# A change to a kernel

A Trainium2 kernel in Tile for eight cores. Each change is traced through the code before it is run; then its result is given, and at the end why.

## The inputs

From the reference program:

~~~python
kernel_name = 'mk_xattn_ffn_d1_seqx_r4_4917d7'
~~~

The reference program's inputs, by name, type and shape, before any split over the cores:

~~~text
x: bfloat16 [16, 256, 256]
ctx_768: bfloat16 [16, 256, 192]
L0_xattn_w_q: bfloat16 [256, 1024]
L0_xattn_w_k: bfloat16 [192, 1024]
L0_xattn_w_v: bfloat16 [192, 1024]
L0_xattn_w_o: bfloat16 [1024, 256]
L0_xattn_b_o: bfloat16 [256]
L0_ffn_router_w: bfloat16 [256, 8]
L0_ffn_router_b: bfloat16 [8]
L0_ffn_w1: bfloat16 [8, 256, 1024]
L0_ffn_b1: bfloat16 [8, 1024]
L0_ffn_w2: bfloat16 [8, 1024, 256]
L0_ffn_b2: bfloat16 [8, 256]
~~~

## The kernel

This version passes the check below. Lines that stand in the diff are not repeated here, as marked.

~~~python
import concourse.bass as bass
from concourse import mybir
from concourse.alu_op_type import AluOpType as A
from concourse.bass import IndirectOffsetOnAxis
AF = mybir.ActivationFunctionType
AX = mybir.AxisListType
BF = mybir.dt.bfloat16
F32 = mybir.dt.float32
U32 = mybir.dt.uint32
# ... lines 10 to 17 stand in the diff
        "ctx_768": (CORES, None, None),
        "L0_ffn_w1": (CORES, None, None),
        "L0_ffn_b1": (CORES, None),
        "L0_ffn_w2": (CORES, None, None),
        "L0_ffn_b2": (CORES, None),
    }
def kernel(tc, ins, outs):
    nc = tc.nc
    out = outs[0]
    V, S, P, T = nc.vector, nc.scalar, nc.gpsimd, nc.tensor
    with (
        tc.sbuf_pool(name="const", bufs=1) as cp,
        tc.sbuf_pool(name="work", bufs=2) as wp,
        tc.sbuf_pool(name="prob", bufs=3) as pp,
        tc.psum_pool(name="ps_s", bufs=2) as ps_s,
        tc.psum_pool(name="ps_o", bufs=2) as ps_o,
# ... lines 34 to 126 stand in the diff
        xT = cp.tile([128, 2, 512], BF, name="xT")
        pc = ps_m.tile([128, 1024], BF, name="pc", tag="m")
        for k in range(2):
# ... lines 130 to 337 stand in the diff
~~~

## The check

Each version is built for the chip and then run in the instruction-level simulator with its race detector on. The run must end, and the outputs must be finite and agree with the reference within bounds. A version can fail by a data race, a semaphore race, a deadlock, NaN or inf, wrong values, a read of memory that it has not written, or a refusal by the build. The simulator fills memory that was never written with NaN and refuses most reads of bytes that still belong to an earlier tile. Tile gives a tile its slot at its first write; tiles of one tag take their slots in the order in which the code first writes them, while other ready work may be reordered; a deadlock over slots is found when the kernel is built.

## Change 1, to the kernel above

~~~diff
--- before.py
+++ after.py
@@ -10,8 +10,10 @@
 CORES = ("core_a", "core_b", "hbm")
 NT = 4
 NSL = 5
-CAP = 640
+ROW = 272
 EPS = 1e-5
+BIG = 65536.0
+CR = 1.5 * 2.0 ** 30
 def input_shard_spec():
     return {
         "x": (CORES, None, None),
@@ -34,93 +36,92 @@
         tc.psum_pool(name="ps_m", bufs=2) as ps_m,
         tc.tile_pool(name="dram", bufs=1, space=bass.MemoryType.DRAM) as dp,
     ):
-        ctx = cp.tile([128, NT, 192], BF, name="ctx")
-        nc.sync.dma_start(out=ctx[:], in_=ins["ctx_768"].rearrange("b (t p) d -> p (b t) d", p=128))
-        xt = cp.tile([128, NT, 256], BF, name="xt")
-        nc.scalar.dma_start(out=xt[:], in_=ins["x"].rearrange("b (t p) d -> p (b t) d", p=128))
-        wk0 = cp.tile([128, 1024], BF, name="wk0")
-        wk1 = cp.tile([64, 1024], BF, name="wk1")
-        wv0 = cp.tile([128, 1024], BF, name="wv0")
-        wv1 = cp.tile([64, 1024], BF, name="wv1")
-        wq = cp.tile([128, 2, 1024], BF, name="wq")
-        wo = cp.tile([128, 8, 256], BF, name="wo")
-        w1 = cp.tile([128, 2, 1024], BF, name="w1")
-        w2 = cp.tile([128, 8, 256], BF, name="w2")
-        nc.sync.dma_start(out=wk0[:], in_=ins["L0_xattn_w_k"][0:128, :])
-        nc.sync.dma_start(out=wk1[:], in_=ins["L0_xattn_w_k"][128:192, :])
-        nc.scalar.dma_start(out=wq[:], in_=ins["L0_xattn_w_q"].rearrange("(k p) n -> p k n", p=128))
-        nc.sync.dma_start(out=wv0[:], in_=ins["L0_xattn_w_v"][0:128, :])
-        nc.sync.dma_start(out=wv1[:], in_=ins["L0_xattn_w_v"][128:192, :])
-        bo = cp.tile([128, 256], BF, name="bo")
-        nc.sync.dma_start(out=bo[:], in_=ins["L0_xattn_b_o"][None, :].broadcast_to([128, 256]))
-        nc.sync.dma_start(out=wo[:], in_=ins["L0_xattn_w_o"].rearrange("(k p) n -> p k n", p=128))
-        rw = cp.tile([128, 2, 8], BF, name="rw")
-        nc.sync.dma_start(out=rw[:], in_=ins["L0_ffn_router_w"].rearrange("(k p) n -> p k n", p=128))
-        rb = cp.tile([128, 8], BF, name="rb")
-        nc.sync.dma_start(out=rb[:], in_=ins["L0_ffn_router_b"][None, :].broadcast_to([128, 8]))
-        b1 = cp.tile([128, 8], BF, name="b1")
-        nc.sync.dma_start(out=b1[:], in_=ins["L0_ffn_b1"].rearrange("o (m p) -> p (o m)", p=128))
-        b2 = cp.tile([1, 256], BF, name="b2")
-        nc.sync.dma_start(out=b2[:], in_=ins["L0_ffn_b2"][:, :])
-        nc.sync.dma_start(out=w1[:], in_=ins["L0_ffn_w1"].rearrange("o (k p) n -> p (o k) n", p=128))
-        nc.sync.dma_start(out=w2[:], in_=ins["L0_ffn_w2"].rearrange("o (k p) n -> p (o k) n", p=128))
+        pid = V.partition_id()
+        S.preload_act_table_set("natural_log_exp_and_others")
+        def load(eng, name, shape, src, dt=BF):
+            t = cp.tile(shape, dt, name=name)
+            eng.dma_start(out=t[:], in_=src)
+            return t
         onesb = cp.tile([128, 128], BF, name="onesb")
         P.memset(onesb[:], 1.0)
         ident = cp.tile([128, 128], BF, name="ident")
         P.affine_select(out=ident[:], in_=onesb[:], pattern=[[-1, 128]], compare_op=A.is_equal,
                         fill=0.0, base=0, channel_multiplier=1)
-        mhalf = cp.tile([128, NT], F32, name="mhalf")
-        P.memset(mhalf[:], -0.5)
-        zero = cp.tile([128, 8192], BF, name="zero")
-        P.memset(zero[:], 0.0)
+        ctx = load(nc.sync, "ctx", [128, NT, 192], ins["ctx_768"].rearrange("b (t p) d -> p (b t) d", p=128))
+        xt = load(nc.scalar, "xt", [128, NT, 256], ins["x"].rearrange("b (t p) d -> p (b t) d", p=128))
+        wk_src = ins["L0_xattn_w_k"].rearrange("(k p) n -> p k n", p=96)
+        wv_src = ins["L0_xattn_w_v"].rearrange("(k p) n -> p k n", p=96)
+        wq_src = ins["L0_xattn_w_q"].rearrange("(k p) n -> p k n", p=128)
+        wk, wv, wq = [], [], []
+        for h in range(2):
+            c = slice(h * 512, (h + 1) * 512)
+            wk.append(load(nc.sync, f"wk{h}", [96, 2, 512], wk_src[:, :, c]))
+            wq.append(load(nc.scalar if h == 0 else nc.sync, f"wq{h}", [128, 2, 512], wq_src[:, :, c]))
+            wv.append(load(nc.sync, f"wv{h}", [96, 2, 512], wv_src[:, :, c]))
+        bo = load(nc.sync, "bo", [128, 256], ins["L0_xattn_b_o"][None, :].broadcast_to([128, 256]))
+        rw = load(nc.sync, "rw", [128, 2, 8], ins["L0_ffn_router_w"].rearrange("(k p) n -> p k n", p=128))
+        rb = load(nc.sync, "rb", [128, 8], ins["L0_ffn_router_b"][None, :].broadcast_to([128, 8]))
+        wo = load(nc.sync, "wo", [128, 8, 256], ins["L0_xattn_w_o"].rearrange("(k p) n -> p k n", p=128))
+        b1 = load(nc.sync, "b1", [128, 8], ins["L0_ffn_b1"].rearrange("o (m p) -> p (o m)", p=128))
+        b2 = load(nc.sync, "b2", [1, 256], ins["L0_ffn_b2"][:, :])
+        w1 = load(nc.sync, "w1", [128, 2, 1024], ins["L0_ffn_w1"].rearrange("o (k p) n -> p (o k) n", p=128))
+        w2 = load(nc.sync, "w2", [128, 8, 256], ins["L0_ffn_w2"].rearrange("o (k p) n -> p (o k) n", p=128))
+        def konst(name, shape, dt, pattern, base, cm):
+            t = cp.tile(shape, dt, name=name)
+            P.iota(t[:], pattern=pattern, base=base, channel_multiplier=cm, allow_small_or_imprecise_dtypes=True)
+            return t
+        identf = cp.tile([128, 128], F32, name="identf")
+        P.tensor_copy(identf[:], ident[:])
+        xb = cp.tile([128, NT, 256], F32, name="xb")
+        P.tensor_tensor(xb[:], xt[:], bo[:, None, :].broadcast_to([128, NT, 256]), A.add)
         mones = cp.tile([128, 128], BF, name="mones")
         P.memset(mones[:], -1.0)
         ntri = cp.tile([128, 128], BF, name="ntri")
         P.affine_select(out=ntri[:], in_=mones[:], pattern=[[-1, 128]], compare_op=A.is_gt,
                         fill=0.0, base=0, channel_multiplier=1)
-        iota1 = cp.tile([128, 128], BF, name="iota1")
-        P.iota(iota1[:], pattern=[[1, 128]], base=1, channel_multiplier=0, allow_small_or_imprecise_dtypes=True)
-        iota5 = cp.tile([128, NSL], F32, name="iota5")
-        P.iota(iota5[:], pattern=[[1, NSL]], base=0, channel_multiplier=0, allow_small_or_imprecise_dtypes=True)
-        thr = cp.tile([128, 4], F32, name="thr")
-        P.iota(thr[:], pattern=[[128, 4]], base=128, channel_multiplier=0, allow_small_or_imprecise_dtypes=True)
-        kinds = cp.tile([128, 32, 5], F32, name="kinds")
-        P.iota(kinds[:, :, 0:1], pattern=[[1, 32], [0, 1]], base=0, channel_multiplier=0, allow_small_or_imprecise_dtypes=True)
-        P.iota(kinds[:, :, 1:2], pattern=[[0, 32], [0, 1]], base=0, channel_multiplier=1, allow_small_or_imprecise_dtypes=True)
-        P.memset(kinds[:, :, 2:3], 1.0)
+        P.affine_select(out=ntri[:], in_=ntri[:], pattern=[[-1, 128]], compare_op=A.not_equal,
+                        fill=-BIG, base=0, channel_multiplier=1)
+        iota1 = konst("iota1", [128, 128], BF, [[1, 128]], 1, 0)
+        iotac = konst("iotac", [128, NSL], F32, [[128, NSL]], int(CR), 0)
+        kinds = cp.tile([128, 32, 2], F32, name="kinds")
+        for b in range(2):
+            P.iota(kinds[:].rearrange("p (r b j) k -> p r b j k", b=2, j=2)[:, :, b, :, 0], pattern=[[256, 8], [128, 2]],
+                   base=b * 2048 - 8192, channel_multiplier=0, allow_small_or_imprecise_dtypes=True)
+        P.iota(kinds[:, :, 1], pattern=[[0, 32]], base=0, channel_multiplier=1, allow_small_or_imprecise_dtypes=True)
         ones32 = cp.tile([128, 32], F32, name="ones32")
         P.memset(ones32[:], 1.0)
-        Yb = dp.tile([4096, 256], BF, name="Yb")
-        nc.gpsimd.dma_start(out=Yb[:].rearrange("(p f) d -> p (f d)", p=128), in_=zero[:])
-        xs = cp.tile([128, NSL, 256], BF, name="xs")
+        xs = cp.tile([128, NSL, ROW], BF, name="xs")
         P.memset(xs[:], 0.0)
         b1f = cp.tile([128, 8], F32, name="b1f")
         P.tensor_copy(b1f[:], b1[:])
-        xb = cp.tile([128, NT, 256], F32, name="xb")
-        P.tensor_tensor(xb[:], xt[:], bo[:, None, :].broadcast_to([128, NT, 256]), A.add)
-        def layernorm(src, j, st):
-            V.bn_stats(st[:, j, 0:6], src)
-        cT0 = cp.tile([128, 512], BF, name="cT0")
-        cT1 = cp.tile([64, 512], BF, name="cT1")
+        zero = cp.tile([128, 2048], BF, name="zero")
+        P.memset(zero[:], 0.0)
+        Yb = dp.tile([4096, 256], BF, name="Yb")
+        for i in range(4):
+            nc.gpsimd.dma_start(out=Yb[i * 1024:(i + 1) * 1024, :].rearrange("(p f) d -> p (f d)", p=128), in_=zero[:])
+        epst = cp.tile([128, 1], F32, name="epst")
+        P.memset(epst[:], EPS)
+        cT = cp.tile([96, 2, 512], BF, name="cT")
         pc = ps_m.tile([128, 1024], BF, name="pc", tag="m")
-        for j in range(NT):
-            T.transpose(pc[:, j * 128:(j + 1) * 128], ctx[:, j, 0:128], ident[:])
-        for j in range(NT):
-            T.transpose(pc[0:64, 512 + j * 128:512 + (j + 1) * 128], ctx[:, j, 128:192], ident[:])
-        V.tensor_copy(cT0[:], pc[:, 0:512])
-        S.copy(cT1[:], pc[0:64, 512:1024])
-        def ln_stats(src, nm):
-            st = cp.tile([128, NT, 6], F32, name="st" + nm)
-            mv = cp.tile([128, NT, 2], F32, name="mv" + nm)
+        for k in range(2):
             for j in range(NT):
-                V.bn_stats(st[:, j, :], src[:, j, :])
-                V.bn_aggr(mv[:, j, :], st[:, j, :])
-            ve = cp.tile([128, NT], F32, name="ve" + nm)
-            V.tensor_scalar(ve[:], mv[:, :, 1], EPS, None, A.add)
-            rs = cp.tile([128, NT], F32, name="rs" + nm)
-            P.tensor_tensor(rs[:], ve[:], mhalf[:], A.pow)
+                T.transpose(pc[0:96, k * 512 + j * 128:k * 512 + (j + 1) * 128], ctx[:, j, k * 96:(k + 1) * 96], ident[:])
+        S.copy(cT[:, 0, :], pc[0:96, 0:512])
+        S.copy(cT[:, 1, :], pc[0:96, 512:1024])
+        def ln_stats(src, js, nm):
+            n = len(js)
+            st = cp.tile([128, n, 6], F32, name="st" + nm)
+            mv = cp.tile([128, n, 2], F32, name="mv" + nm)
+            for i, j in enumerate(js):
+                V.bn_stats(st[:, i, :], src[:, j, :])
+            for i, j in enumerate(js):
+                V.bn_aggr(mv[:, i, :], st[:, i, :])
+            lv = cp.tile([128, n], F32, name="lv" + nm)
+            S.activation(lv[:], mv[:, :, 1], AF.Ln, bias=epst[:])
+            rs = cp.tile([128, n], F32, name="rs" + nm)
+            S.activation(rs[:], lv[:], AF.Exp, scale=-0.5)
             return mv, rs
-        mv, rs = ln_stats(xt, "1")
+        mv, rs = ln_stats(xt, range(NT), "1")
         xh = cp.tile([128, NT, 256], BF, name="xh")
         for j in range(NT):
             V.tensor_scalar(xh[:, j, :], xt[:, j, :], mv[:, j, 0:1], rs[:, j:j + 1], A.subtract, A.mult)
@@ -130,208 +131,210 @@
             for j in range(NT):
                 T.transpose(pc[:, k * 512 + j * 128:k * 512 + (j + 1) * 128], xh[:, j, k * 128:(k + 1) * 128], ident[:])
         V.tensor_copy(xT[:].rearrange("p a b -> p (a b)"), pc[:])
-        kT = cp.tile([128, 8, 512], BF, name="kT")
-        qT = cp.tile([128, 8, 512], BF, name="qT")
         vv = cp.tile([128, NT, 1024], BF, name="vv")
         aT = cp.tile([128, 8, 512], BF, name="aT")
-        def proj_qk(hp):
-            c = slice(hp * 128, (hp + 1) * 128)
-            pk = ps_m.tile([128, 512], F32, name="pk", tag="m")
-            T.matmul(pk[:], wk0[:, c], cT0[:], start=True, stop=False)
-            T.matmul(pk[:], wk1[:, c], cT1[:], start=False, stop=True)
-            V.tensor_copy(kT[:, hp, :], pk[:])
-            pq = ps_m.tile([128, 512], F32, name="pq", tag="m")
-            T.matmul(pq[:], wq[:, 0, c], xT[:, 0, :], start=True, stop=False)
-            T.matmul(pq[:], wq[:, 1, c], xT[:, 1, :], start=False, stop=True)
-            V.tensor_copy(qT[:, hp, :], pq[:])
-        def proj_v(j, half):
+        sums = cp.tile([128, 16, 256], F32, name="sums")
+        def proj_qk(b, hp):
+            h, c = hp // 4, slice((hp % 4) * 128, (hp % 4 + 1) * 128)
+            t = slice(b * 256, (b + 1) * 256)
+            pk = ps_m.tile([128, 2, 256], F32, name="pk", tag="m")
+            for k in range(2):
+                T.matmul(pk[:, 0, :], wk[h][:, k, c], cT[:, k, t], start=(k == 0), stop=(k == 1))
+            for k in range(2):
+                T.matmul(pk[:, 1, :], wq[h][:, k, c], xT[:, k, t], start=(k == 0), stop=(k == 1))
+            kq = pp.tile([128, 2, 256], BF, name="kq")
+            V.tensor_copy(kq[:], pk[:])
+            return kq
+        def proj_v(j, h):
             pv = ps_m.tile([128, 512], F32, name="pv", tag="m")
             t = slice(j * 128, (j + 1) * 128)
-            c = slice(half * 512, (half + 1) * 512)
-            T.matmul(pv[:], cT0[:, t], wv0[:, c], start=True, stop=False)
-            T.matmul(pv[:], cT1[:, t], wv1[:, c], start=False, stop=True)
-            S.copy(vv[:, j, c], pv[:])
-        def scores(hp, b):
+            for k in range(2):
+                T.matmul(pv[:], cT[:, k, t], wv[h][:, k, :], start=(k == 0), stop=(k == 1))
+            V.tensor_copy(vv[:, j, h * 512:(h + 1) * 512], pv[:])
+        def scores(kq):
             ps = ps_s.tile([128, 2, 2, 256], F32, name="ps", tag="s")
             for kt in range(2):
                 for h in range(2):
-                    T.matmul(ps[:, h, kt, :], kT[h * 64:(h + 1) * 64, hp, b * 256 + kt * 128:b * 256 + (kt + 1) * 128],
-                             qT[h * 64:(h + 1) * 64, hp, b * 256:(b + 1) * 256], start=True, stop=True)
+                    r = slice(h * 64, (h + 1) * 64)
+                    T.matmul(ps[:, h, kt, :], kq[r, 0, kt * 128:(kt + 1) * 128], kq[r, 1, :], start=True, stop=True)
             pT = pp.tile([128, 2, 2, 256], BF, name="pT")
             S.activation(pT[:].rearrange("p a b c -> p (a b c)"), ps[:].rearrange("p a b c -> p (a b c)"), AF.Exp, scale=0.125)
             return pT
-        def attnv(hp, b, pT):
+        def attnv(b, hp, pT):
             po = ps_o.tile([128, 2, 256], F32, name="po", tag="o")
+            for kt in range(2):
+                for h in range(2):
+                    T.matmul(po[h * 64:(h + 1) * 64, 1, :], onesb[:, 0:64], pT[:, h, kt, :],
+                             start=(kt == 0), stop=(kt == 1))
             for kt in range(2):
                 for h in range(2):
                     c = (2 * hp + h) * 64
                     T.matmul(po[h * 64:(h + 1) * 64, 0, :], vv[:, 2 * b + kt, c:c + 64], pT[:, h, kt, :],
                              start=(kt == 0), stop=(kt == 1))
-            for kt in range(2):
-                for h in range(2):
-                    T.matmul(po[h * 64:(h + 1) * 64, 1, :], onesb[:, 0:64], pT[:, h, kt, :],
-                             start=(kt == 0), stop=(kt == 1))
+            ls = wp.tile([128, 256], F32, name="ls")
+            S.activation(ls[:], po[:, 1, :], AF.Ln)
             rc = wp.tile([128, 256], F32, name="rc")
-            V.reciprocal(rc[:], po[:, 1, :])
+            S.activation(rc[:], ls[:], AF.Exp, scale=-1.0)
+            V.tensor_copy(sums[:, b * 8 + hp, :], po[:, 1, :])
             V.tensor_tensor(aT[:, hp, b * 256:(b + 1) * 256], po[:, 0, :], rc[:], A.mult)
-        proj_qk(0)
-        prev = None
-        for hp in range(8):
-            for b in range(2):
-                pT = scores(hp, b)
-                if hp == 0:
-                    for j in (2 * b, 2 * b + 1):
-                        proj_v(j, 0)
-                if hp == 2:
-                    for j in (2 * b, 2 * b + 1):
-                        proj_v(j, 1)
-                if b == 0 and hp < 7:
-                    proj_qk(hp + 1)
-                if prev is not None:
-                    attnv(*prev)
-                prev = (hp, b, pT)
-        attnv(*prev)
         x2 = cp.tile([128, NT, 256], F32, name="x2")
-        for j in range(NT):
+        hx = cp.tile([128, NT, ROW], BF, name="hx")
+        wc = cp.tile([128, 2, 8], F32, name="wc")
+        def router_weights():
+            pb = ps_m.tile([128, 8], F32, name="pb", tag="m")
+            for k in range(2):
+                T.matmul(pb[:], onesb[:], rw[:, k, :], start=(k == 0), stop=(k == 1))
+            wbar = cp.tile([128, 8], F32, name="wbar")
+            V.tensor_copy(wbar[:], pb[:])
+            for k in range(2):
+                V.scalar_tensor_tensor(wc[:, k, :], wbar[:], -1.0 / 256, rw[:, k, :], A.mult, A.add)
+        def w_o(j):
             pw = ps_m.tile([128, 256], F32, name="pw", tag="m")
             for hp in range(8):
                 T.matmul(pw[:], aT[:, hp, j * 128:(j + 1) * 128], wo[:, hp, :], start=(hp == 0), stop=(hp == 7))
             V.tensor_tensor(x2[:, j, :], pw[:], xb[:, j, :], A.add)
-        mv, rs = ln_stats(x2, "2")
-        hi = cp.tile([128, NT, 256], BF, name="hi")
-        lo = cp.tile([128, NT, 256], BF, name="lo")
-        for j in range(NT):
-            xl = wp.tile([128, 256], F32, name="xl")
-            V.tensor_scalar(xl[:], x2[:, j, :], mv[:, j, 0:1], rs[:, j:j + 1], A.subtract, A.mult)
-            V.tensor_copy(hi[:, j, :], xl[:])
-            V.tensor_tensor(lo[:, j, :], xl[:], hi[:, j, :], A.subtract)
-        xlT = cp.tile([128, 2, 2, 512], BF, name="xlT")
-        for i, src in enumerate((hi, lo)):
-            pc = ps_m.tile([128, 1024], BF, name="pc", tag="m")
-            for k in range(2):
-                for j in range(NT):
-                    T.transpose(pc[:, k * 512 + j * 128:k * 512 + (j + 1) * 128], src[:, j, k * 128:(k + 1) * 128], ident[:])
-            (V.tensor_copy if i == 0 else S.copy)(xlT[:, i].rearrange("p a b -> p (a b)"), pc[:])
-        pl = ps_o.tile([128, NT, 8], F32, name="pl", tag="o")
-        for j in range(NT):
-            n = 0
+        def router(b, cc, M, sm_):
+            js = (2 * b, 2 * b + 1)
+            pt = ps_m.tile([128, 2, 256], F32, name="pt", tag="m")
+            for i, j in enumerate(js):
+                for k in range(2):
+                    T.transpose(pt[:, k, i * 128:(i + 1) * 128], x2[:, j, k * 128:(k + 1) * 128], identf[:])
+            x2T = cp.tile([128, 2, 256], F32, name=f"x2T{b}")
+            S.copy(x2T[:], pt[:])
+            mv, rs = ln_stats(x2, js, f"r{b}")
+            pl = ps_o.tile([128, 2, 8], F32, name="pl", tag="o")
             for i in range(2):
                 for k in range(2):
-                    T.matmul(pl[:, j, :], xlT[:, i, k, j * 128:(j + 1) * 128], rw[:, k, :], start=(n == 0), stop=(n == 3))
-                    n += 1
-        lg = cp.tile([128, NT, 8], F32, name="lg")
-        V.tensor_tensor(lg[:], pl[:], rb[:, None, :].broadcast_to([128, NT, 8]), A.add)
-        mx = cp.tile([128, NT, 8], F32, name="mx")
-        for j in range(NT):
-            V.max(mx[:, j, :], lg[:, j, :])
-        sel = cp.tile([128, NT, 8], F32, name="sel")
-        V.tensor_tensor(sel[:], lg[:], mx[:, :, 1:2].broadcast_to([128, NT, 8]), A.is_ge)
-        dl = cp.tile([128, NT, 8], F32, name="dl")
-        V.tensor_tensor(dl[:], lg[:], mx[:, :, 0:1].broadcast_to([128, NT, 8]), A.subtract)
-        ex = cp.tile([128, NT, 8], F32, name="ex")
-        S.activation(ex[:], dl[:], AF.Exp)
-        sm = cp.tile([128, NT], F32, name="sm")
-        V.reduce_sum(sm[:], ex[:], axis=AX.X)
-        rc4 = cp.tile([128, NT], F32, name="rc4")
-        V.reciprocal(rc4[:], sm[:])
-        gt = cp.tile([128, NT, 8], F32, name="gt")
-        V.tensor_tensor(gt[:], ex[:], rc4[:, :, None].broadcast_to([128, NT, 8]), A.mult)
-        V.tensor_tensor(gt[:], gt[:], sel[:], A.mult)
-        gs = cp.tile([128, 8, NT], F32, name="gs")
-        V.scalar_tensor_tensor(gs[:].rearrange("p e j -> p j e"), sel[:], -1.0, gt[:], A.add, A.add)
-        X = dp.tile([4096, 256], BF, name="X")
-        G = cp.tile([128, 8, NT], F32, name="G")
-        with tc.collective(replica_groups=[list(range(8))], shared_outs=[G[:], X[:]], sems=2) as cc:
-            s1, s2 = cc.sems
-            n1 = cc.remote_dma_broadcast_einops(G[:], gs[:], remote_sem=s1, rearrange="R p S j -> S p R j")
-            n2 = cc.remote_dma_broadcast_einops(X[:], hi[:], remote_sem=s2, repeat="R p j f -> S (R j p) f")
-            cc.wait_inc(s1, n1, acquire=[G[:]])
-            cc.wait_inc(s2, n2, acquire=[X[:]])
-        Gf = G[:].rearrange("p r j -> p (r j)")
-        M = cp.tile([128, 32], BF, name="M")
-        V.tensor_scalar(M[:], Gf, 0.0, None, A.is_ge)
-        pp1 = ps_o.tile([128, 2, 32], F32, name="pp1", tag="o")
-        T.matmul(pp1[:, 0, :], ntri[:], M[:], start=True, stop=True)
-        T.matmul(pp1[:, 1, :], onesb[:], M[:], start=True, stop=True)
-        sc = cp.tile([128, 32], F32, name="sc")
-        V.tensor_tensor_scan(sc[:], ones32[:], pp1[:, 1, :], 0.0, A.mult, A.add)
-        pos = cp.tile([128, 32], F32, name="pos")
-        V.tensor_tensor(pos[:], sc[:], pp1[:, 0, :], A.add)
-        vm = cp.tile([128, 32], F32, name="vm")
-        V.scalar_tensor_tensor(vm[:], pos[:], CAP + 0.5, M[:], A.is_le, A.mult)
-        u = cp.tile([128, 32], F32, name="u")
-        V.tensor_tensor(u[:], pos[:], vm[:], A.mult)
-        ge = cp.tile([128, 32, 4], F32, name="ge")
-        V.tensor_tensor(ge[:], u[:, :, None].broadcast_to([128, 32, 4]), thr[:, None, :].broadcast_to([128, 32, 4]), A.is_gt)
-        aa = cp.tile([128, 32], F32, name="aa")
-        V.reduce_sum(aa[:], ge[:], axis=AX.X)
-        bb = cp.tile([128, 32], BF, name="bb")
-        V.scalar_tensor_tensor(bb[:], aa[:], -128.0, u[:], A.mult, A.add)
-        oha = cp.tile([128, 32, NSL], F32, name="oha")
-        V.tensor_tensor(oha[:], aa[:, :, None].broadcast_to([128, 32, NSL]), iota5[:, None, :].broadcast_to([128, 32, NSL]), A.is_equal)
-        ghi = cp.tile([128, 32], BF, name="ghi")
-        P.tensor_copy(ghi[:], Gf)
-        P.tensor_copy(kinds[:, :, 3:4], ghi[:, :, None])
-        P.tensor_tensor(kinds[:, :, 4:5], Gf[:, :, None], ghi[:, :, None], A.subtract)
-        rhs = cp.tile([128, 32, 5, NSL], BF, name="rhs")
-        V.tensor_tensor(rhs[:], oha[:, :, None, :].broadcast_to([128, 32, 5, NSL]),
-                        kinds[:, :, :, None].broadcast_to([128, 32, 5, NSL]), A.mult)
-        ohb = cp.tile([128, 32, 128], BF, name="ohb")
-        for c in range(4):
-            g = slice(c * 8, (c + 1) * 8)
-            V.tensor_tensor(ohb[:, g, :], iota1[:, None, :].broadcast_to([128, 8, 128]),
-                            bb[:, g, None].broadcast_to([128, 8, 128]), A.is_equal)
-        pi = ps_o.tile([128, 5, NSL], F32, name="pi", tag="o")
-        for g in range(32):
-            T.matmul(pi[:].rearrange("p a b -> p (a b)"), ohb[:, g, :], rhs[:, g].rearrange("p a b -> p (a b)"),
-                     start=(g == 0), stop=(g == 31))
-        r5 = cp.tile([128, 5, NSL], F32, name="r5")
-        V.tensor_copy(r5[:], pi[:])
-        ix = cp.tile([128, NSL], F32, name="ix")
-        V.scalar_tensor_tensor(ix[:], r5[:, 0, :], 128.0, r5[:, 1, :], A.mult, A.add)
-        V.scalar_tensor_tensor(ix[:], r5[:, 2, :], -8192.0, ix[:], A.mult, A.add)
-        idx = cp.tile([128, NSL], U32, name="idx")
-        V.tensor_scalar(idx[:], ix[:], 8192.0, None, A.add)
-        gate = cp.tile([128, NSL], F32, name="gate")
-        V.tensor_tensor(gate[:], r5[:, 3, :], r5[:, 4, :], A.add)
-        for a in range(NSL):
-            P.indirect_dma_start(out=xs[:, a, :], out_offset=None, in_=X[:, :],
-                                 in_offset=IndirectOffsetOnAxis(ap=idx[:, a:a + 1], axis=0),
-                                 bounds_check=4095, oob_is_err=False)
-        xsT = cp.tile([128, 2, 640], BF, name="xsT")
-        for a in range(NSL):
-            pc = ps_m.tile([128, 2, 128], BF, name="pcs", tag="m")
-            for k in range(2):
-                T.transpose(pc[:, k, :], xs[:, a, k * 128:(k + 1) * 128], ident[:])
-            V.tensor_copy(xsT[:, :, a * 128:(a + 1) * 128], pc[:])
-        hT = cp.tile([128, 8, 640], BF, name="hT")
-        ys = cp.tile([128, NSL, 256], BF, name="ys")
-        for lo_, hi_ in ((0, 256), (256, 640)):
-            for m in range(8):
-                ph = ps_s.tile([128, 512], F32, name="ph", tag="s")
+                    T.matmul(pl[:, i, :], x2T[:, k, i * 128:(i + 1) * 128], wc[:, k, :], start=(k == 0), stop=(k == 1))
+            lg = cp.tile([128, 2, 8], F32, name=f"lg{b}")
+            mx = cp.tile([128, 2, 8], F32, name=f"mx{b}")
+            for i in range(2):
+                V.scalar_tensor_tensor(lg[:, i, :], pl[:, i, :], rs[:, i:i + 1], rb[:], A.mult, A.add)
+            for i in range(2):
+                V.max(mx[:, i, :], lg[:, i, :])
+            sel = cp.tile([128, 8, 2], BF, name=f"sel{b}")
+            V.tensor_tensor(sel[:].rearrange("p e j -> p j e"), lg[:], mx[:, :, 1:2].broadcast_to([128, 2, 8]), A.is_ge)
+            n = cc.remote_dma_broadcast_einops(M[:], sel[:], remote_sem=sm_, rearrange="R p S j -> S p R j")
+            cc.wait_inc(sm_, n, acquire=[M[:]])
+            dl = cp.tile([128, 2, 8], F32, name=f"dl{b}")
+            V.tensor_tensor(dl[:], lg[:], mx[:, :, 0:1].broadcast_to([128, 2, 8]), A.subtract)
+            ex = cp.tile([128, 2, 8], F32, name=f"ex{b}")
+            S.activation(ex[:], dl[:], AF.Exp)
+            sm = cp.tile([128, 2], F32, name=f"sm{b}")
+            V.reduce_sum(sm[:], ex[:], axis=AX.X)
+            rc4 = cp.tile([128, 2], F32, name=f"rc4{b}")
+            V.reciprocal(rc4[:], sm[:])
+            for i, j in enumerate(js):
+                V.tensor_scalar(hx[:, j, 0:256], x2[:, j, :], mv[:, i, 0:1], rs[:, i:i + 1], A.subtract, A.mult)
+                V.tensor_scalar(hx[:, j, 256:272].bitcast(F32), ex[:, i, :], rc4[:, i:i + 1], None, A.mult)
+        X = dp.tile([4096, ROW], BF, name="X")
+        Ms = [cp.tile([128, 8, 2], BF, name=f"M{b}") for b in range(2)]
+        Yr = [cp.tile([128, 8, 2, 256], BF, name=f"Yr{b}") for b in range(2)]
+        fin = [cp.tile([128, 2, 256], BF, name=f"fin{b}") for b in range(2)]
+        every = [cp.tile([128, 8, 2, 256], BF, name=f"every{b}") for b in range(2)]
+        shared = [t[:] for t in (*Ms, X, *Yr, *every)]
+        with tc.collective(replica_groups=[list(range(8))], shared_outs=shared, sems=8) as cc:
+            def dispatch(b):
+                n = cc.remote_dma_broadcast_einops(X[b * 2048:(b + 1) * 2048, :], hx[:, 2 * b:2 * b + 2, :], remote_sem=cc.sems[2 + b],
+                                                   repeat="R p j f -> S (R j p) f")
+                cc.wait_inc(cc.sems[2 + b], n, acquire=[X[:]])
+            kq = proj_qk(0, 0)
+            prev = None
+            vjobs = {0: [(0, 0), (1, 0)], 1: [(0, 1)], 2: [(1, 1)], 4: [(2, 0)], 5: [(3, 0)], 6: [(2, 1)], 7: [(3, 1)]}
+            for i in range(16):
+                b, hp = divmod(i, 8)
+                pT = scores(kq)
+                for j, h in vjobs.get(i, ()):
+                    proj_v(j, h)
+                if i < 15:
+                    kq = proj_qk(*divmod(i + 1, 8))
+                if prev is not None:
+                    attnv(*prev)
+                prev = (b, hp, pT)
+                if i == 8:
+                    router_weights()
+                if i == 9:
+                    w_o(0)
+                if i == 10:
+                    w_o(1)
+                if i == 11:
+                    router(0, cc, Ms[0], cc.sems[0])
+                    dispatch(0)
+            attnv(*prev)
+            w_o(2)
+            w_o(3)
+            router(1, cc, Ms[1], cc.sems[1])
+            dispatch(1)
+            S.preload_act_table(AF.Gelu)
+            pp1 = ps_o.tile([128, 2, 8, 2, 2], F32, name="pp1", tag="o")
+            for b in range(2):
+                T.matmul(pp1[:, 0, :, b, :], ntri[:], Ms[b][:], start=True, stop=True)
+                T.matmul(pp1[:, 1, :, b, :], onesb[:], Ms[b][:], start=True, stop=True)
+            sc = cp.tile([128, 32], F32, name="sc")
+            V.tensor_tensor_scan(sc[:], ones32[:], pp1[:, 1].rearrange("p r b j -> p (r b j)"), 0.0, A.mult, A.add)
+            w = cp.tile([128, 32], F32, name="w")
+            V.tensor_tensor(w[:], sc[:], pp1[:, 0].rearrange("p r b j -> p (r b j)"), A.add)
+            t = cp.tile([128, 32], F32, name="t")
+            V.tensor_scalar(t[:], w[:], BIG - 64.5, CR, A.add, A.add)
+            t2 = cp.tile([128, 32], F32, name="t2")
+            V.tensor_scalar(t2[:], t[:], CR, BIG, A.subtract, A.subtract)
+            bb = cp.tile([128, 32], F32, name="bb")
+            V.tensor_tensor(bb[:], w[:], t2[:], A.subtract)
+            oha = cp.tile([128, 32, NSL], F32, name="oha")
+            V.tensor_tensor(oha[:], t[:, :, None].broadcast_to([128, 32, NSL]), iotac[:, None, :].broadcast_to([128, 32, NSL]), A.is_equal)
+            rhs = cp.tile([128, 32, 2, NSL], BF, name="rhs")
+            for k in range(2):
+                P.tensor_tensor(rhs[:, :, k, :], oha[:], kinds[:, :, k:k + 1].broadcast_to([128, 32, NSL]), A.mult)
+            ohb = cp.tile([128, 32, 128], BF, name="ohb")
+            pi = ps_o.tile([128, 2, NSL], F32, name="pi", tag="o")
+            for g in range(32):
+                V.tensor_scalar(ohb[:, g, :], iota1[:], bb[:, g:g + 1], None, A.is_equal)
+                T.matmul(pi[:], ohb[:, g, :], rhs[:, g], start=(g == 0), stop=(g == 31))
+            r5 = cp.tile([128, 2, NSL], F32, name="r5")
+            V.tensor_copy(r5[:], pi[:])
+            idx = cp.tile([128, NSL], U32, name="idx")
+            V.scalar_tensor_tensor(idx[:], r5[:, 0, :], 8192.0, r5[:, 1, :], A.add, A.add)
+            for a in range(NSL):
+                P.indirect_dma_start(out=xs[:, a, :], out_offset=None, in_=X[:, :],
+                                     in_offset=IndirectOffsetOnAxis(ap=idx[:, a:a + 1], axis=0),
+                                     bounds_check=4095, oob_is_err=False)
+            xsT = cp.tile([128, 2, 640], BF, name="xsT")
+            gate = cp.tile([128, NSL, 1], F32, name="gate")
+            for a in range(NSL):
+                pc = ps_m.tile([128, 2, 128], BF, name="pcs", tag="m")
                 for k in range(2):
-                    T.matmul(ph[:, 0:hi_ - lo_], w1[:, k, m * 128:(m + 1) * 128], xsT[:, k, lo_:hi_], start=(k == 0), stop=(k == 1))
-                S.activation(hT[:, m, lo_:hi_], ph[:, 0:hi_ - lo_], AF.Gelu, bias=b1f[:, m:m + 1])
-            for a in range(lo_ // 128, hi_ // 128):
-                py = ps_o.tile([128, 256], F32, name="py", tag="o")
-                T.matmul(py[:], onesb[0:1, :], b2[:], start=True, stop=False)
+                    T.transpose(pc[:, k, :], xs[:, a, k * 128:(k + 1) * 128], ident[:])
+                V.tensor_copy(xsT[:, :, a * 128:(a + 1) * 128], pc[:])
+                V.tensor_copy(gate[:, a, :], xs[:, a, 256:272].bitcast(F32)[:, bass.ds(pid, 1)])
+            hT = cp.tile([128, 8, 640], BF, name="hT")
+            ys = cp.tile([128, NSL, 256], BF, name="ys")
+            for lo_, hi_ in ((0, 256), (256, 640)):
                 for m in range(8):
-                    T.matmul(py[:], hT[:, m, a * 128:(a + 1) * 128], w2[:, m, :], start=False, stop=(m == 7))
-                V.tensor_scalar(ys[:, a, :], py[:], gate[:, a:a + 1], None, A.mult)
-                P.indirect_dma_start(out=Yb[:, :], out_offset=IndirectOffsetOnAxis(ap=idx[:, a:a + 1], axis=0),
-                                     in_=ys[:, a, :], in_offset=None, bounds_check=4095, oob_is_err=False)
-        Yr = cp.tile([128, 8, NT, 256], BF, name="Yr")
-        fin = cp.tile([128, NT, 256], BF, name="fin")
-        every = cp.tile([128, 8, NT, 256], BF, name="every")
-        with tc.collective(replica_groups=[list(range(8))], shared_outs=[Yr[:], every[:]], sems=2) as cc:
-            s1, s2 = cc.sems
-            n1 = cc.remote_dma_broadcast_einops(Yr[:], Yb[:], remote_sem=s1, rearrange="R (S j p) f -> S p R j f", sizes={"j": NT, "p": 128})
-            cc.wait_inc(s1, n1, acquire=[Yr[:]])
-            for j in range(0, NT, 2):
+                    ph = ps_s.tile([128, 512], F32, name="ph", tag="s")
+                    for k in range(2):
+                        T.matmul(ph[:, 0:hi_ - lo_], w1[:, k, m * 128:(m + 1) * 128], xsT[:, k, lo_:hi_], start=(k == 0), stop=(k == 1))
+                    S.activation(hT[:, m, lo_:hi_], ph[:, 0:hi_ - lo_], AF.Gelu, bias=b1f[:, m:m + 1])
+                for a in range(lo_ // 128, hi_ // 128):
+                    py = ps_o.tile([128, 256], F32, name="py", tag="o")
+                    T.matmul(py[:], onesb[0:1, :], b2[:], start=True, stop=False)
+                    for m in range(8):
+                        T.matmul(py[:], hT[:, m, a * 128:(a + 1) * 128], w2[:, m, :], start=False, stop=(m == 7))
+                    V.tensor_scalar(ys[:, a, :], py[:], gate[:, a, :], None, A.mult)
+                    st = P.indirect_dma_start(out=Yb[:, :], out_offset=IndirectOffsetOnAxis(ap=idx[:, a:a + 1], axis=0),
+                                              in_=ys[:, a, :], in_offset=None, bounds_check=4095, oob_is_err=False)
+                    if a > 0:
+                        tc.declare_no_dep(st.ins, group="scatter", reason="the scatters write different rows")
+                    tc.add_to_no_dep_group("scatter", st.ins)
+            ns = [cc.remote_dma_broadcast_einops(Yr[b][:], Yb[b * 2048:(b + 1) * 2048, :], remote_sem=cc.sems[4 + b],
+                                                 rearrange="R (S j p) f -> S p R j f", sizes={"j": 2, "p": 128}) for b in range(2)]
+            for b in range(2):
+                cc.wait_inc(cc.sems[4 + b], ns[b], acquire=[Yr[b][:]])
                 pf = ps_m.tile([128, 512], F32, name="pf", tag="m")
                 for r in range(8):
-                    T.matmul(pf[:], ident[:], Yr[:, r, j:j + 2, :].rearrange("p a b -> p (a b)"), start=(r == 0), stop=(r == 7))
-                V.tensor_tensor(fin[:, j:j + 2, :].rearrange("p a b -> p (a b)"), pf[:], x2[:, j:j + 2, :].rearrange("p a b -> p (a b)"), A.add)
-            n2 = cc.remote_dma_broadcast_einops(every[:], fin[:], remote_sem=s2, repeat="R p j f -> S p R j f")
-            cc.wait_inc(s2, n2, acquire=[every[:]])
-        nc.sync.dma_start(out=out[:, :, :].flatten().rearrange("(r j p f) -> p r j f", r=8, p=128, f=256), in_=every[:])
+                    T.matmul(pf[:], ident[:], Yr[b][:, r].rearrange("p a b -> p (a b)"), start=(r == 0), stop=(r == 7))
+                V.tensor_tensor(fin[b][:].rearrange("p a b -> p (a b)"), pf[:], x2[:, 2 * b:2 * b + 2, :].rearrange("p a b -> p (a b)"), A.add)
+                n = cc.remote_dma_broadcast_einops(every[b][:], fin[b][:], remote_sem=cc.sems[6 + b], repeat="R p j f -> S p R j f")
+                cc.wait_inc(cc.sems[6 + b], n, acquire=[every[b][:]])
+                for j in range(2):
+                    (nc.sync if j == 0 else nc.scalar).dma_start(
+                        out=out[:, :, :].rearrange("(r b) (j p) f -> b j p r f", b=2, p=128)[b, j], in_=every[b][:, :, j, :])
~~~

### Trace

1. Hunks in the diff's order.
 - Constants: `CAP` goes; `ROW = 272`, `BIG`, `CR` come.
 - Loads go through `load`; wk/wv become two `[96, 2, 512]` tiles each and wq two `[128, 2, 512]` tiles; `identf`, `iotac`, new `ntri` and `kinds`, `xs` with 272 columns, Yb cleared in four DMAs.
 - `ln_stats` uses Ln and Exp on ScalarE.
 - Attention is per batch: `kq` tiles, po order swapped, `rc` by Ln/Exp, new `sums`.
 - The router uses centred weights in fp32; one collective with eight semaphores holds everything; masks, X, Yr and every are split by b.
 - Slot arithmetic is replaced; the gate travels in the X row; scatters join a no-dep group; the output goes in four DMAs.

2. Does everything fit? The largest SBUF tiles per partition are `sums` 16384, Yr 16384, every 16384, hT 10240, vv, aT and ohb 8192 each; weights come to about 24 KiB, the rest to well under 60 KiB. The total is near 165 KiB, far below the roughly 208 KiB usable. PSUM: `ps` is 4 KiB in two slots (4 banks), "o" two banks, "m" two banks; `pk`, `pt`, `pc` and `pf` are each exactly 2048 bytes. Eight banks.

3. Contraction of 192 as 2 x 96. The weight view `"(k p) n -> p k n", p=96` puts row k*96+p at (p,k). The transposes take `ctx[:, j, k * 96:(k + 1) * 96]` into `pc[0:96, ...]`, and cT copies both halves. Rows match and partitions 96 to 127 are never read.

4. Accumulation bits in shared banks. In `proj_qk`, pk half 0 gets start and stop before half 1 starts; clearing bits leaves data. In `attnv`, sums for kt=0 open on partitions 0-63 then 64-127, different quadrants; kt=1 adds; only then does half 0 start. As the Trainium skill's PSUM page states, the zero region is bank x quadrants and only bits are cleared, so the completed sums survive. `pl` finishes i=0 before i=1. `pp1` has only single-matmul groups.

5. Bank conflict on po? ScalarE reads `po[:, 1, :]` for Ln, VectorE copies it to `sums`, then reads `po[:, 0, :]`. Two engines on one bank would collide on the chip, reads included. Tile serializes same-bank pairs of two engines within a tensor, so these are ordered. `sums` is written and never read, a dead store only.

6. Attention schedule. i=0: `proj_v(0,0)`, `(1,0)`; the attnv for (0,0) runs at i=1 and reads vv 0,1 half 0. hp=4 is consumed at i=5; half 1 came at i=1 and 2. Batch 1 is first consumed at i=9; its half 0 came at 4 and 5, half 1 at 6 and 7. attnv(0,7) runs in i=8, and `w_o(0)` comes at i=9, so all aT of batch 0 are written. `w_o(2)` follows the last attnv. kq and pT have three slots with at most two live.

7. Router algebra. `wc = wbar * (-1/256) + rw`, where wbar is the column sum over 256, so x2·wc equals (x2-mean)·rw; then `* rs + rb`. The fp32 transposes use `identf` and an fp32 pt. `lg` takes one PSUM input, `pl`. `epst` is set before Ln reads it as bias. Values agree with the old formula.

8. Position arithmetic. ntri is -1 for p>i and, after the second select, -65536 on the diagonal (exact in bf16). For a selected token w = pos - 65536; otherwise w has no offset. `t` adds 65471.5, giving pos-64.5, then 1.5*2^30, where the fp32 spacing is 128. pos=1: -63.5 rounds to 0. pos=128: 63.5 to 0. pos=129: 64.5 to 128. pos=640: 575.5 to 512. Integers minus 64.5 never tie. `iotac` holds CR+128a, exact, and int(CR)=1610612736 is below 2^31. pos=641 gives 640 and matches no slot, the old CAP. Unselected tokens land near CR+65536, no match. `bb = w - t2` is pos-128a, 1 to 128, matching `iota1`.

9. Row numbers. `kinds` at (r,b,j) is 256r+128j+2048b-8192, and the second kind is p. Multiples of 128 up to 8192 are exact in bf16. X is written at b*2048 plus `(R j p)` = 256R+128j+p, the same row. An empty slot gives idx 8192, above `bounds_check=4095`, so xs keeps its memset zero and the scatter skips it. pp1's layout (r b j) agrees with the scan's.

10. Gate. `hx[:, j, 256:272].bitcast(F32)` is eight floats at byte j*544+512, 4-byte aligned; all eight probabilities are written before dispatch. The receiver takes column pid with a register that VectorE obtained, on VectorE. An unfilled slot gives gate 0. The expert index equals the S index of the mask exchange provided that partition_id is the core's rank; nothing printed contradicts it.

11. Semaphores and order between cores. sems 0/1 serve masks, 2/3 X halves, 4/5 Yr, 6/7 every; each has one broadcast and one `wait_inc`. So no increment can meet another wait. Every core sends the mask before waiting, in the same program order, so no circular wait shows. Does the acquire of whole X at dispatch(0) hurt dispatch(1)? No read of X comes before the gathers, which follow both acquires. dispatch(0) reads hx columns 0:2 while router(1) writes 2:4.

12. Yb. Four memset DMAs cover 4 x 1024 rows (2048 elements per partition each). Scatters a>0 drop dependencies on group "scatter", which contains scatters only; the zero fills stay ordered. Scattered rows are distinct, because each filled slot has its own token. Could the Yr sends miss scatters 0 to 3? They read `Yb[b * 2048:...]`, and with the chain cut they must depend on all five; the printed lines show no exemption for that reader. How the builder records it is unseen; this is the riskiest place.

13. Return and output. `"R (S j p) f -> S p R j f"` with j=2, p=128 inverts X's row order inside each half. pf sums eight r of 512 columns; fin adds x2 columns 2b..2b+1. The output view `[b, j]` leaves p r f, equal to `every[b][:, :, j, :]`. The four writes are disjoint.

14. Weighing. No definite fault was found: shapes, banks, rounding and row maps agree. The riskiest new access is the Yr broadcast after unordered scatters; it is closed by the group being limited to scatters, `tc.add_to_no_dep_group("scatter", st.ins)`. Leftover risks are a race there and a refusal of the register-indexed gate. The forecast is a pass.

Verdict before the run: it passes the check (chance of passing: 75 in 100).

### Result

The version produced NaN or inf.

~~~text
concourse.bass_interp.WorkerFailure: Worker process crashed during simulation: 3 (exit code 1)
Worker 3 raised bass_rust.NonfiniteError: hx_233 has 6 nan elements, 0.008616727941176471%
~~~

## Trying a fix

Worker 3 found 6 NaN elements in `hx`. 6 divided by 0.008616727941176471% is 69632 = 128*2*272, so the operand is the half that a `dispatch` sends, counted as bf16. The changed line writing `hx[:, j, 256:272].bitcast(F32)` puts eight fp32 probabilities there. Each low half is an arbitrary 16-bit word, and 254 of 65536 patterns are bf16 NaNs. The 128*2*8 = 2048 low halves make about eight expected, near 6. The probabilities themselves are likely finite. The rows in `X` and the gather into `xs` carry the same words. A repair can make every sent element a finite bf16 number while keeping the gate in the row. Splitting it into bf16 high part and bf16 remainder fits `ROW`, as the old kernel split G; both ends must change.

~~~diff
--- before.py
+++ after.py
@@ -225,7 +225,10 @@
             rc4 = cp.tile([128, 2], F32, name=f"rc4{b}")
             V.reciprocal(rc4[:], sm[:])
+            gt = cp.tile([128, 2, 8], F32, name=f"gt{b}")
             for i, j in enumerate(js):
                 V.tensor_scalar(hx[:, j, 0:256], x2[:, j, :], mv[:, i, 0:1], rs[:, i:i + 1], A.subtract, A.mult)
-                V.tensor_scalar(hx[:, j, 256:272].bitcast(F32), ex[:, i, :], rc4[:, i:i + 1], None, A.mult)
+                V.tensor_scalar(gt[:, i, :], ex[:, i, :], rc4[:, i:i + 1], None, A.mult)
+                V.tensor_copy(hx[:, j, 256:264], gt[:, i, :])
+                V.tensor_tensor(hx[:, j, 264:272], gt[:, i, :], hx[:, j, 256:264], A.subtract)
         X = dp.tile([4096, ROW], BF, name="X")
         Ms = [cp.tile([128, 8, 2], BF, name=f"M{b}") for b in range(2)]
@@ -301,4 +304,5 @@
             xsT = cp.tile([128, 2, 640], BF, name="xsT")
             gate = cp.tile([128, NSL, 1], F32, name="gate")
+            gall = cp.tile([128, NSL, 8], F32, name="gall")
             for a in range(NSL):
                 pc = ps_m.tile([128, 2, 128], BF, name="pcs", tag="m")
@@ -306,5 +310,6 @@
                     T.transpose(pc[:, k, :], xs[:, a, k * 128:(k + 1) * 128], ident[:])
                 V.tensor_copy(xsT[:, :, a * 128:(a + 1) * 128], pc[:])
-                V.tensor_copy(gate[:, a, :], xs[:, a, 256:272].bitcast(F32)[:, bass.ds(pid, 1)])
+                V.tensor_tensor(gall[:, a, :], xs[:, a, 256:264], xs[:, a, 264:272], A.add)
+                V.tensor_copy(gate[:, a, :], gall[:, a, :][:, bass.ds(pid, 1)])
             hT = cp.tile([128, 8, 640], BF, name="hT")
             ys = cp.tile([128, NSL, 256], BF, name="ys")
~~~

Each of the sixteen gate elements is now a finite bf16 number, in `hx`, `X` and `xs` alike. The sum returns the gate to about sixteen bits, as the old split did, and empty slots still give 0. The new tiles take 288 bytes per partition. The register-indexed copy keeps its form, now on an fp32 tile. What the crash hid remains the larger risk: the gathers, the scatters in their no-dep group and the return broadcasts have likely not run yet. Chance of passing: 80 in 100.

The patched version passed the check.

The run confirms that splitting the gate clears the NaN report, and that the gathers, the scatter group and the return broadcasts pass the check; the patched version was not run on a chip. The patch removes what the checker reported, since the words sent are now finite bf16 numbers. It gives up the fp32 gate carried through `X` for about sixteen bits, at the cost of extra VectorE instructions. No run tested its two ends apart.

## Why change 1 failed

The deciding rule, that elements are judged by the dtype under which an access reads them, follows from the message and the code. `hx` is declared `BF`, and a `bitcast` in the writing line changes only that write. The message names the tile, not the instruction. The `dispatch` send is the only printed line that reads `hx`, and its shape gives the count. Before the change `X` took only the bf16 tile `hi`, and the gates went from `gs` to `G`, both `F32`, in a broadcast of their own.

On a chip the DMA is a plain copy, as the Trainium skill's DMA page gives for ordinary copies, so only the checker objects; not run there.

The trace in hindsight. Step 10 went wrong. It took `hx[:, j, 256:272].bitcast(F32)`, checked the 4-byte alignment and that "all eight probabilities are written before dispatch", and closed. It assumed that valid floats stay valid whichever dtype the next access uses. Step 11 saw dispatch read `hx` but looked only at ordering. The declaration `hx = cp.tile([128, NT, ROW], BF, name="hx")` beside the full-row send shows the bf16 reading, and with 2048 low halves per send a NaN pattern was nearly certain. No step asked where finite data could look non-finite, so step 14 ranked the wrong place.

The two leftover risks of steps 12 and 14 did not materialise: the patched version keeps the scatter group, and still indexes the gate by register, now on the fp32 tile `gall`. Steps 2, 8 and 9, on space, positions and row numbers, hold.

To carry over. When a change packs fp32 values into a bf16 buffer by `bitcast`, check every later access that still reads those bytes as bf16: low halves of floats can be NaN patterns that the simulator reports. Sending a bf16 high part and a bf16 remainder, avoids it; declaring the row fp32 and bitcasting the finite bf16 part should too, by the same rule.
